# A change to a kernel

A Trainium2 kernel in raw Bass. Each change is traced through the code before it is run; then its result is given, and at the end why.

## The inputs

From the reference program:

~~~python
kernel_name = 'mk_gnn_ffn_d4_gnn_r16_95bd05'
~~~

The reference program's inputs, by name, type and shape:

~~~text
x: float32 [3125, 256]
src: int32 [50000]
dst: int32 [50000]
edge_attr_256: float32 [50000, 256]
L0_gnn_W_lin: float32 [256, 256]
L0_gnn_b_lin: float32 [256]
L0_gnn_W_gat: float32 [256, 256]
L0_gnn_attn_l: float32 [8, 32]
L0_gnn_attn_r: float32 [8, 32]
L0_gnn_gat_bias: float32 [256]
L0_ffn_router_w: float32 [32, 256]
L0_ffn_router_b: float32 [32]
L0_ffn_W1: float32 [32, 256, 64]
L0_ffn_b1: float32 [32, 64]
L0_ffn_W2: float32 [32, 64, 256]
L0_ffn_b2: float32 [32, 256]
L1_gnn_W1: float32 [256, 256]
L1_gnn_b1: float32 [256]
L1_gnn_W2: float32 [256, 256]
L1_gnn_b2: float32 [256]
L1_gnn_W3: float32 [256, 256]
L1_gnn_b3: float32 [256]
L1_gnn_W4: float32 [8, 256]
L1_gnn_b4: float32 [8]
L1_gnn_W5: float32 [8, 256]
L1_gnn_b5: float32 [8]
L1_ffn_Wr: float32 [256, 8]
L1_ffn_br: float32 [8]
L1_ffn_W1: float32 [8, 256, 512]
L1_ffn_b1: float32 [8, 512]
L1_ffn_W2: float32 [8, 512, 256]
L1_ffn_b2: float32 [8, 256]
L1_ffn_gamma: float32 [256]
L1_ffn_beta: float32 [256]
L2_gnn_W1: float32 [4, 256, 512]
L2_gnn_b1: float32 [4, 512]
L2_gnn_bn1_gamma: float32 [4, 512]
L2_gnn_bn1_beta: float32 [4, 512]
L2_gnn_W2: float32 [4, 512, 256]
L2_gnn_b2: float32 [4, 256]
L2_gnn_bn2_gamma: float32 [4, 256]
L2_gnn_bn2_beta: float32 [4, 256]
L2_ffn_Wg: float32 [256, 8]
L2_ffn_bg: float32 [8]
L2_ffn_bias: float32 [8]
L2_ffn_W1: float32 [8, 256, 512]
L2_ffn_b1: float32 [8, 512]
L2_ffn_W2: float32 [8, 512, 256]
L2_ffn_b2: float32 [8, 256]
L3_gnn_W: float32 [256, 256]
L3_gnn_att_src: float32 [8, 32]
L3_gnn_att_dst: float32 [8, 32]
L3_gnn_bias: float32 [256]
L3_gnn_ln_gamma: float32 [256]
L3_gnn_ln_beta: float32 [256]
L3_ffn_attention_mask: float32 [8, 1, 1, 256]
L3_ffn_wr: float32 [256, 1]
L3_ffn_br: float32 [1]
L3_ffn_w1: float32 [256, 1024]
L3_ffn_b1: float32 [1024]
L3_ffn_w2: float32 [1024, 256]
L3_ffn_b2: float32 [256]
~~~

## The kernel

This version passes the check below. Parts that the changes do not touch are left out, as marked.

~~~python
from contextlib import ExitStack, contextmanager
import numpy as np
import concourse.bass as bass
from concourse import mybir
F32 = mybir.dt.float32
I32 = mybir.dt.int32
U32 = mybir.dt.uint32
BF16 = mybir.dt.bfloat16
U16 = mybir.dt.uint16
ALU = mybir.AluOpType
ACT = mybir.ActivationFunctionType
AX = mybir.AxisListType
ENGINE = mybir.EngineType
N, E, D = 3125, 50000, 256
P = 125
T = N // P
EP = 128
CS = -(-E // EP)
# ... lines 19 to 21 left out
QUAD = 4
RING = 64
LOOPS = CS // RING
S = -(-(CS + T - 1) // QUAD) * QUAD
TAIL = S - LOOPS * RING
BANKS = 8
RUNS = 16
RC = -(-CS // RUNS)
C = RUNS * RC
RUN = RC * EP
# ... lines 32 to 37 left out
EH = TH * H
WINDOW = 2 * 128 - H
EDGE_COLS = 512
# ... lines 41 to 46 left out
UNIT = 5
# ... lines 48 to 50 left out
STRIP_COLS = (T + 1) * STRIP
STRIP_SLOTS = 8
# ... lines 53 to 60 stand in the diff
class Tools:
    def __init__(self, steps, loads=()):
        self.steps, self.loads = steps, loads
class Steps:
    def __init__(self, eng, sem):
        self.eng, self.sem, self.n, self.i, self.per = eng, sem, 0, None, 0
# ... lines 67 to 73 left out
    def wait(self, n=None):
# ... lines 75 to 88 left out
class Stage:
    def __init__(self, nc, g, name):
        self.nc, self.g, self.name, self.ctx, self.taken = nc, g, name, ExitStack(), []
# ... lines 92 to 97 left out
    def sb(self, name, shape, dt=F32):
        return self.ctx.enter_context(self.nc.sbuf_tensor(f"{self.name}_{name}", shape, dt))
# ... lines 100 to 105 left out
    def sems(self, name, n):
        return [self.sem(f"{name}{i}") for i in range(n)]
    def gathers(self, n, count, first=0):
        numbers = range(first, first + n)
        got = [self.g.gather_sems[i] for i in numbers], [self.g.gathered[i] for i in numbers]
        for k, i in enumerate(numbers):
            self.g.gathered[i] += 16 * (count[k] if isinstance(count, list) else count)
        return got
    def dram(self, name, shape, dt=F32):
        return self.nc.dram_tensor(f"{self.name}_{name}", shape, dt, kind="Internal").ap()
# ... lines 116 to 135 left out
    last = T // GRP - 1
# ... lines 137 to 145 left out
    last = T // GRP - 1
# ... lines 147 to 186 left out
        first = st.sb("first", [1, CS])
# ... lines 188 to 204 left out
        last = st.sb("last", [P, C])
# ... lines 206 to 223 left out
        x_in, small_in, win_in, rows_in = st.sem("x_in"), st.sem("small_in"), st.sem("win_in"), st.gathers(4, 1)[0]
        tabs_out, tabs_in, made = st.sem("tabs_out"), st.sem("tabs_in"), st.sem("made")
        spread_first, summed, dv, steps_known = st.sem("spread_first"), st.sem("summed"), st.sem("dv"), st.sem("steps_known")
# ... lines 227 to 399 left out
def norm_stats(nc, g, name, values=None):
# ... lines 401 to 428 left out
            def _(act):
                act.wait_ge(var_ready, 1)
                act.activation(sd[:], var[:], ACT.Sqrt, bias=eps[:]).then_inc(sd_ready, 1)
def sum_rows(nc, g, name, table, acc):
    with Stage(nc, g, name) as st:
        rows = st.sb("rows", [EP, RING, D])
        hot, part = hots(nc, g, st)
        landed, hot_ready, summed, added = (st.sem(n) for n in ("landed", "hot_ready", "summed", "added"))
        rows_in, before = ring_gathers(st)
        with st.block() as block:
            @block.gpsimd
            def _(pool):
                gather_chunks(pool, g, table, rows, rows_in, summed)
            @block.sync
            def _(sp):
                def quad(s, j):
                    if chunks_in(s, j):
                        wait_for_rows(sp, rows_in, before, s, j)
                        sp.sem_inc(landed, chunks_in(s, j))
                for_quads(sp, quad)
            @block.vector
            def _(v):
                v.sem_inc(added, BANKS)
                for_quads_ahead(v, lambda s, j: make_hot(v, g, hot, s, j, hot_ready),
                                lambda s, j: add_parts(nc, v, g, acc, part, D, s, j, summed, added))
            @block.tensor
            def _(pe):
                multiply_steps(nc, pe, g, hot, part, rows, D, hot_ready, added, landed, summed)
# ... lines 457 to 466 left out
        acc = st0.sb("acc", [P, T, D])
        ring = st0.sb("ring", [128, UNITS_HELD, 3, UNIT * P])
# ... lines 469 to 481 left out
                def _(sp):
                    load_layer(sp, A, 0, w1, w2, cols, w_in)
                    for q in range(UNITS_HELD):
                        load_adjacency(sp, g, adj, ring, 0, 0, q)
                    sp.wait_ge(w_in, 48)
# ... lines 487 to 503 left out
    last = T // GRP - 1
# ... lines 505 to 546 left out
        summed, turn_ready, z_done, z_out = (st.sem(n) for n in ("summed", "turn_ready", "z_done", "z_out"))
# ... lines 548 to 671 left out
        hid_ready, turned, put = (st.sem(n) for n in ("hid_ready", "turned", "put"))
# ... lines 673 to 706 left out
def to_first_edges(pool, g, ready, by, values, done):
    for t in range(T):
# ... lines 709 to 715 stand in the diff
            firsts = st.sb("firsts", [EP, C, H])
            block_in = st.sb("block_in", [EP, 4, RUNS * H])
            tp = [st.ps(f"tp{j}", [128, 512]) for j in range(4)]
            firsts_in, block_ready, turned, put, gated = (st.sem(n) for n in ("firsts_in", "block_ready", "turned", "put", "gated"))
            by_run = firsts[:].rearrange("p (r c) h -> p c r h", r=RUNS)
            with st.block() as block:
# ... lines 722 to 727 stand in the diff
                    for c in range(RC):
# ... lines 729 to 734 stand in the diff
                        pe.wait_ge(block_ready, c + 1)
                        if c >= 4:
                            pe.wait_ge(put, c - 3)
                        pe.transpose(tp[c % 4][:, 0:EP], block_in[:, c % 4, :], g.ident[0:EP, 0:EP]).then_inc(turned, 1)
                @block.vector
                def _(v):
                    v.tensor_scalar(gate[:], g.border[:], -1.0, 1.0, ALU.mult, ALU.add).then_inc(gated, 1)
                    for c in range(RC):
                        v.wait_ge(turned, c + 1)
# ... lines 744 to 751 stand in the diff
        hot = st.sb("hot", [P, AHEAD, 2, BC])
# ... lines 753 to 755 left out
        hot_ready, looked_up, picked, added, put, mixed, extra_in = (
            st.sem(n) for n in ("hot_ready", "looked_up", "picked", "added", "put", "mixed", "extra_in"))
        places_in = st.sems("places_in", LOADS)
        ring.rows_in, ring.before = ring_gathers(st)
        more = st.sb("more", [128, RUN]) if extra is not None else None
        with st.block() as block:
            @block.sync
            def _(sp):
                if extra is not None:
                    sp.dma_start(more[:], extra).then_inc(extra_in, 16)
# ... lines 766 to 772 left out
            def _(pool):
                if extra is not None:
# ... lines 775 to 780 stand in the diff
                    n, j = u // GROUP, u % GROUP
# ... lines 782 to 812 left out
            def _(pe):
# ... lines 814 to 820 left out
                def add_tiles(u):
# ... lines 822 to 825 left out
                    pe.matmul(joined[b % 2][:, 0:BC], g.of_head[0:EH, (RUNS - 1 - r) * H:(RUNS - 1 - r) * H + 128], pick[:, u % AHEAD, :],
                              start=(r == 0), stop=(r == RUNS - 1)).then_inc(added, 1)
                look_up(0)
                for u in range(UNITS_ALL):
# ... lines 830 to 836 stand in the diff
        rows = st.sb("rows", [1, 4, 128])
# ... lines 838 to 842 left out
        first = st.sb("first", [128, RUN]) if out_b is None else None
        ways = [(out_f[:], gate[:, 0:RUN], values[:])]
        ends_at = [out_f[:, RUN - 1:RUN]]
        if out_b is None:
            ends_at = [first[:, RUN - 1:RUN]]
        else:
            ways.append((out_b[:, ::-1], gate[:, RUN:0:-1], values[:, ::-1]))
# ... lines 850 to 855 stand in the diff
                for n, has in enumerate((g.has_border, g.has_border_back)):
                    if op == "max":
                        q.mark(v.tensor_scalar(gates[:, n:n + 1], has[:], -BIG, None, ALU.mult))
# ... lines 859 to 883 left out
            def _(pe):
                pe.wait_ge(ends, 1)
                for n, end in enumerate(ends_at):
                    for m, c in enumerate((end, gates[:, n:n + 1])):
                        pe.transpose(rp[0:1, (2 * n + m) * 128:(2 * n + m + 1) * 128], c, g.ident[:]).then_inc(turned, 1)
# ... lines 889 to 913 stand in the diff
                q.mark(v.scalar_tensor_tensor(logit[:], logit[:], slope, logit[:], ALU.mult, ALU.max))
            q.wait()
        def second(v, q):
# ... lines 917 to 921 left out
        def third(v, q):
            q.then(v.tensor_scalar(gate[:], g.border[:], -1.0, 1.0, ALU.mult, ALU.add))
        def fourth(v, q):
            q.then(v.tensor_tensor(fwd[:], fwd[:], bwd[:], ALU.add))
# ... lines 926 to 944 stand in the diff
                        if m >= 4:
                            pe.wait_ge(put, m - 3)
                        pe.transpose(tp[m % 4][:, 0:128], x[:, c * EP:(c + 1) * EP], g.ident[:]).then_inc(turned, 1)
                @block.vector
                def _(v):
# ... lines 950 to 953 left out
                    if mean is not None:
# ... lines 955 to 967 stand in the diff
            st.sem(n) for n in ("hot_ready", "weight_ready", "msg_ready", "summed", "added"))
        cleared = st.sem("cleared")
        if edge is not None:
            feats_t, result, kept_in = edge
            ef = st.sb("ef", [128, SLOTS, KD, EDGE_COLS])
            own = st.ps("own", [128, 512])
            ef_in = st.sems("ef_in", SLOTS)
            projected, own_put, own_out = st.sem("projected"), st.sem("own_put"), st.sem("own_out")
            ef_v = feats_t.rearrange("(k p) e -> p k e", p=128)
        with st.block() as block:
            @block.scalar
            def _(act):
# ... lines 980 to 984 left out
                for c in range(0, CS, QUAD):
# ... lines 986 to 989 left out
                    if c >= RING:
                        act.wait_ge(summed, c + n - 1 - RING + T)
                    act.activation(rows[:, c % RING:c % RING + n, D:], weight[:, c:c + n, :], ACT.Copy).then_inc(weight_ready, 1)
                if edge is not None:
                    for b in range(put, LOOPS + 1):
# ... lines 995 to 1001 stand in the diff
                def step(s, j):
                    make_hot(v, g, hot, s, j, hot_ready)
# ... lines 1004 to 1010 stand in the diff
# ... lines 1011 to 1016 left out
            def _(pe):
                def project(s, j):
# ... lines 1019 to 1023 left out
                    else:
                        pe.wait_ge(ef_in[slot], s * (16 * QUADS // SLOTS // RING) + 16 * (q // SLOTS + 1))
                        units = [(q, 0, EDGE_COLS)]
                    if q == 0:
                        pe.wait_ge(own_put, LOOPS if isinstance(s, int) else s // RING)
                    for r, lo, n in units:
                        for k in range(KD):
                            mm = pe.matmul(own[:, 0:n], g.edge_proj[:, k, (RUNS - 1 - r) * H:(RUNS - 1 - r) * H + 128], ef[:, slot, k, lo:lo + n],
                                           start=(r == 0 and k == 0), stop=(r == RUNS - 1 and k == KD - 1))
                    mm.then_inc(projected, 1)
# ... lines 1034 to 1051 stand in the diff
                    sp.dma_start(result[:, LOOPS * EDGE_COLS:], kept_in[:, LOOPS * EDGE_COLS:]).then_inc(own_out, 16)
                    sp.wait_ge(own_out, 32)
def attention_in(nc, g, name, lin, w, att, feat, ends, table, el):
    with Stage(nc, g, name) as st:
# ... lines 1056 to 1071 left out
        kept = st.sem("kept")
        (sent,), (before,) = st.gathers(1, T)
# ... lines 1074 to 1091 left out
            def _(pool):
                to_first_edges(pool, g, ends_ready, 2, ends[:, :, H:], sent)
# ... lines 1094 to 1177 left out
def gat(nc, g, A):
    norm_stats(nc, g, "gat_norm")
    with Stage(nc, g, "gat") as st0:
# ... lines 1181 to 1198 stand in the diff
            z = st.sb("z", [P, GRP, D])
# ... lines 1200 to 1202 left out
                def _(sp):
                    sp.dma_start(bias[:], spread(A["L0_gnn_gat_bias"])).then_inc(b_in, 16)
# ... lines 1205 to 1216 left out
def gat_loops(nc, g, A):
    norm_stats(nc, g, "loops_norm")
    with Stage(nc, g, "loops") as st0:
        table = st0.dram("table", (N, D))
        el = st0.sb("el", [P, 2, EH])
        ends = st0.sb("ends", [P, T, 2 * H])
        with Stage(nc, g, "loops_feat") as st:
            feat = st.sb("feat", [P, T, D])
            attention_in(nc, g, "loops_in", None, A["L3_gnn_W"],
                         [a.rearrange("h d -> (h d)") for a in (A["L3_gnn_att_src"], A["L3_gnn_att_dst"])], feat, ends, table, el)
# ... lines 1227 to 1238 stand in the diff
            own, most, edge_scale, own_scale, den = (st.sb(n, [P, T, H]) for n in ("own", "most", "edge_scale", "own_scale", "den"))
# ... lines 1240 to 1242 left out
            with st.block() as block:
                @block.sync
                def _(sp):
                    sp.dma_start(bias[:], spread(A["L3_gnn_bias"])).then_inc(b_in, 16)
                    for t in range(0, T, GRP):
                        sp.dma_start(feat[:, t:t + GRP, :], table.rearrange("(t p) d -> p t d", p=P)[:, t:t + GRP, :]).then_inc(feat_in, 16)
                @block.scalar
                def _(act):
                    act.wait_ge(before_exp, 1)
                    act.activation(edge_scale[:], edge_scale[:], ACT.Exp).then_inc(exps, 1)
                    act.activation(own_scale[:], own_scale[:], ACT.Exp).then_inc(exps, 1)
# ... lines 1254 to 1280 left out
def add_normed(nc, g, name, values, gamma, beta):
    with Stage(nc, g, name) as st:
# ... lines 1283 to 1285 left out
        with st.block() as block:
            @block.sync
            def _(sp):
                sp.dma_start(gb[:, 0, :], spread(gamma)).then_inc(c_in, 16)
                sp.dma_start(gb[:, 1, :], spread(beta)).then_inc(c_in, 16)
            @block.vector
            def _(v):
                q = Steps(v, dv)
                v.wait_ge(c_in, 32)
                with q.loop(T // GRP, GRP + 3) as i:
                    x = g.x[:, at(i, GRP), :]
                    for j in range(GRP):
                        t = i * GRP + j
                        q.mark(v.tensor_scalar(z[:, j, :], values[:, bass.ds(t, 1), 0:D].rearrange("p t d -> p (t d)"), g.mean[:, bass.ds(t, 1)],
                                               g.rstd[:, bass.ds(t, 1)], ALU.subtract, ALU.mult))
                    q.wait()
# ... lines 1302 to 1310 stand in the diff
        own_in = st.sems("own_in", RING // 2 // QUAD)
# ... lines 1312 to 1314 left out
        with st.block() as block:
            @block.scalar
            def _(act):
                for c in range(0, CS, QUAD):
                    n = min(QUAD, CS - c)
                    if c >= RING:
                        act.wait_ge(summed, c + n - 1 - RING + T)
                    act.activation(rows[:, c % RING:c % RING + n, D], mean[:, c:c + n], ACT.Copy).then_inc(msg_ready, 1)
                    for k in range(c, c + n):
                        act.wait_ge(mixed, k + 1)
# ... lines 1325 to 1345 stand in the diff
                        v.tensor_tensor(rows[:, k:k + n, 0:D], rows[:, k:k + n, 0:D], own[:, k % OWN:k % OWN + n, :], ALU.add).then_inc(mixed, n)
# ... lines 1347 to 1351 left out
            def _(pe):
                def quad(s, j):
                    for k, slot in enumerate(load_steps(nc, ENGINE.PE, g.slot_of, s + j, QUAD, RING - 1), j):
# ... lines 1355 to 1361 left out
                        pe.matmul(part[k % BANKS][:, 0:D + 1], hot[:, k % BANKS, :], rows[:, bass.ds(slot, 1), :].rearrange("p a d -> p (a d)"),
                                  start=True, stop=True).then_inc(summed, 1)
                for_quads(pe, quad)
def edge_gat(nc, g, A):
    norm_stats(nc, g, "edge_norm")
    with Stage(nc, g, "edge") as st0:
# ... lines 1368 to 1385 stand in the diff
        w1 = st.sb("w1", [128, KD, D])
# ... lines 1387 to 1393 left out
        rows = st.sb("rows", [P, T, D])
# ... lines 1395 to 1399 left out
        w_in, made, proj_done, proj_ready, dv, normed, x_turned, x_t_ready, kept, e_done, e_out, out = (
            st.sem(n) for n in ("w_in", "made", "proj_done", "proj_ready", "dv", "normed", "x_turned", "x_t_ready", "kept", "e_done", "e_out", "out"))
        (sent,), (before,) = st.gathers(1, T)
# ... lines 1403 to 1419 left out
            def _(pool):
                to_first_edges(pool, g, e_out, 1, ends[:, :, H:], sent)
# ... lines 1422 to 1493 left out
        w_in, normed, turned, x_t_ready, done, taken, own_put, alone_put, bent, x_added, dv = (
            st.sem(n) for n in ("w_in", "normed", "turned", "x_t_ready", "done", "taken", "own_put", "alone_put", "bent", "x_added", "dv"))
# ... lines 1496 to 1498 left out
            def _(sp):
                sp.dma_start(w23[:, :, 0:D], A["L1_gnn_W2_t"].rearrange("(k p) n -> p k n", p=128)).then_inc(w_in, 16)
                sp.dma_start(w23[:, :, D:], A["L1_gnn_W3_t"].rearrange("(k p) n -> p k n", p=128)).then_inc(w_in, 16)
                sp.dma_start(w1[:], A["L1_gnn_W1_t"].rearrange("(k p) n -> p k n", p=128)).then_inc(w_in, 16)
                for n, v in enumerate((A["L1_gnn_b2"], A["L1_gnn_b3"], A["L1_gnn_b1"])):
                    sp.dma_start(b[:, n, :], spread(v)).then_inc(w_in, 16)
# ... lines 1505 to 1578 left out
        w_in, normed, turned, part_ready, kept, done, out = (
            st.sem(n) for n in ("w_in", "normed", "turned", "part_ready", "kept", "done", "out"))
        with st.block() as block:
            @block.sync
            def _(sp):
                if heads is not None:
                    sp.dma_start(w[:], heads).then_inc(w_in, 16)
                    sp.dma_start(b[:], spread(bias)).then_inc(w_in, 16)
# ... lines 1587 to 1639 left out
        hid_done, hid_ready, taken, put, dv = (st.sem(n) for n in ("hid_done", "hid_ready", "taken", "put", "dv"))
# ... lines 1641 to 1700 left out
        w_in, normed, turned, turn_ready, kept, done, out = (
            st.sem(n) for n in ("w_in", "normed", "turned", "turn_ready", "kept", "done", "out"))
# ... lines 1703 to 1764 left out
        dv, waited, gap_ready, exp_ready = (st.sem(n) for n in ("dv", "waited", "gap_ready", "exp_ready"))
# ... lines 1766 to 1799 left out
                def _(act):
                    act.wait_ge(gap_ready, 1)
                    act.activation(share[:, :, 1], share[:, :, 1], ACT.Exp).then_inc(exp_ready, 1)
# ... lines 1803 to 1807 left out
        before = st.sb("before", [P, P])
# ... lines 1809 to 1811 left out
        gate = st.sb("gate", [P, experts, T])
# ... lines 1813 to 1826 left out
        made, ready, counted, dv = (st.sem(n) for n in ("made", "ready", "counted", "dv"))
        with st.block() as block:
            @block.gpsimd
            def _(pool):
                pool.iota(pid[:], pattern=[[0, 1]], base=0, channel_multiplier=1, allow_small_or_imprecise_dtypes=True).then_inc(made, 1)
                pool.iota(starts[:], pattern=[[P, T]], base=0, channel_multiplier=0, allow_small_or_imprecise_dtypes=True).then_inc(made, 1)
                pool.iota(number[:], pattern=[[BODY_TILES, SEAT_BODIES], [1, 4]], base=0, channel_multiplier=0,
                          allow_small_or_imprecise_dtypes=True).then_inc(made, 1)
                pool.memset(ones[:], 1.0).then_inc(made, 1)
# ... lines 1836 to 1899 left out
            rows = st1.sb("rows", [P, T, D])
            logit = st1.sb("logit", [P, T, experts])
# ... lines 1902 to 1912 left out
                    def _(pool):
                        for n in range(top):
                            for t in range(T):
                                pool.indirect_dma_start(out=g.seats, out_offset=bass.IndirectOffsetOnAxis(ap=seat[:, n, t:t + 1], axis=0),
                                                        in_=rows[:, t, :], in_offset=None).then_inc(sent, 16)
                    @block.sync
                    def _(sp):
                        sp.wait_ge(g.weights_in, g.weights_due)
                        sp.wait_ge(sent, before + 16 * top * T)
        expert_tiles(nc, g, f"{name}_ffn", expert_of, w1s, b1s, w2s, b2s, results, experts, hidden, HM, FB)
        seats_back(nc, g, f"{name}_back", seat, share, results, top, relu)
def expert_tiles(nc, g, name, expert_of, w1s, b1s, w2s, b2s, results, experts, hidden, HM, FB):
    BT = BODY_TILES
    with Stage(nc, g, name) as st:
        rows = st.sb("rows", [P, BT, D])
# ... lines 1928 to 1934 left out
        rows_in, y_out = st.sems("rows_in", BT), st.sems("y_out", BT)
# ... lines 1936 to 1943 left out
                def load(s, j):
                    sp.dma_start(rows[:, j:j + 1, :], by_tile[0][:, bass.ds(s + j, 1), :]).then_inc(rows_in[j], 16)
# ... lines 1946 to 2017 left out
def seats_back(nc, g, name, seat, share, results, top, relu):
    PLACES = 8
    with Stage(nc, g, name) as st:
        rows = st.sb("rows", [P, PLACES, D])
        added = st.sem("added")
        order = [(t, n) for t in range(T) for n in range(top)]
        rows_in, before = st.gathers(PLACES, [len(order[j::PLACES]) for j in range(PLACES)])
        with st.block() as block:
            @block.gpsimd
            def _(pool):
                for m, (t, n) in enumerate(order):
                    if m >= PLACES:
                        pool.wait_ge(added, m - PLACES + 1)
                    pool.indirect_dma_start(out=rows[:, m % PLACES, :], out_offset=None, in_=results,
                                            in_offset=bass.IndirectOffsetOnAxis(ap=seat[:, n, t:t + 1], axis=0)).then_inc(rows_in[m % PLACES], 16)
# ... lines 2033 to 2066 left out
            mean = st.sb("mean", [128, KD])
# ... lines 2068 to 2080 left out
            sp_ = st.ps("sp", [128, 512])
# ... lines 2082 to 2103 left out
                def _(act):
                    for n, x in enumerate((p, r, share)):
                        act.wait_ge(exp_in, n + 1)
                        act.activation(x[:], x[:], ACT.Exp).then_inc(exp_out, 1)
# ... lines 2108 to 2194 left out
        weight = st0.sb("weight", [P, T, 1])
        all_w = st0.sb("all_w", [P, N])
        y = st0.sb("y", [P, T, D])
        count = st0.sb("count", [P, 3, T])
        before = st0.sb("before", [P, P])
# ... lines 2200 to 2202 left out
            rows = st.sb("rows", [T, P])
# ... lines 2204 to 2208 left out
                def _(act):
                    act.dma_start(w1s[:], A["L3_ffn_w1"].rearrange("(k p) n -> p k n", p=128)).then_inc(w_in, 16)
                    act.dma_start(w2s[:], A["L3_ffn_w2"].rearrange("(f p) n -> p f n", p=128)).then_inc(w_in, 16)
                    act.dma_start(b1s[:], A["L3_ffn_b1_col"]).then_inc(w_in, 16)
                    act.dma_start(b2s[:], spread(A["L3_ffn_b2"])).then_inc(w_in, 16)
                    act.wait_ge(w_in, 64)
                @block.sync
                def _(sp):
                    sp.wait_ge(rows_ready, 1)
                    sp.dma_start(row_d.rearrange("(t p) -> t p", p=P), rows[:]).then_inc(row_out, 16)
                    sp.wait_ge(row_out, 16)
                    sp.dma_start(all_w[:], spread(row_d)).then_inc(row_in, 16)
                    sp.wait_ge(row_in, 16)
                @block.gpsimd
                def _(pool):
                    pool.iota(pid[:], pattern=[[0, 1]], base=0, channel_multiplier=1, allow_small_or_imprecise_dtypes=True).then_inc(made, 1)
                @block.tensor
                def _(pe):
                    pe.transpose(rp[:, 0:P], weight[:, :, 0], g.ident[0:P, 0:P]).then_inc(turned, 1)
# ... lines 2228 to 2274 left out
def chunks_in(s, j):
    if not isinstance(s, int):
# ... lines 2277 to 2283 stand in the diff
            pool.wait_ge(summed, min(c + QUAD - 1, CS - 1) - RING + T)
        pool.indirect_dma_start(out=rows[:, c % RING, 0:D], out_offset=None, in_=table,
                                in_offset=bass.IndirectOffsetOnAxis(ap=g.src_e[:, c:c + 1], axis=0),
                                ).then_inc(rows_in[c % RING // QUAD], 16)
def wait_for_rows(eng, rows_in, before, s, j):
    sem = j % RING // QUAD
    eng.wait_ge(rows_in[sem], (s + j // RING * RING) * (16 * QUAD // RING) + (before[sem] + 16 * chunks_in(s, j)))
# ... lines 2291 to 2296 left out
def add_parts(nc, v, g, acc, part, width, s, j, summed, added):
    held = len(part)
# ... lines 2299 to 2304 left out
def multiply_steps(nc, pe, g, hot, part, rows, width, hot_ready, added, ready, summed, then=None):
# ... lines 2306 to 2328 left out
def keep_source_ends(v, ready, count, ends, el, kept):
    v.wait_ge(ready, count)
    by_tile = el[:].rearrange("p k (t h) -> p k t h", h=H)
    v.memset(by_tile[:, 1, T // 2:, :], 0.0).then_inc(kept, 1)
    v.tensor_copy(by_tile[:, 0, :, :], ends[:, 0:T:2, 0:H]).then_inc(kept, 1)
    v.tensor_copy(by_tile[:, 1, 0:T // 2, :], ends[:, 1:T:2, 0:H]).then_inc(kept, 1)
    v.wait_ge(kept, 3)
class Ring:
# ... lines 2337 to 2342 stand in the diff
                                in_offset=bass.IndirectOffsetOnAxis(ap=g.src_e[:, c:c + 1], axis=0),
                                ).then_inc(ring.rows_in[c // QUAD], 16)
# ... lines 2345 to 2353 left out
def adjacency_steps(nc, g, A, lo_s, far_s, numbers, strip_of, end_of):
    J = 6
    PS = STRIP_STEPS // J
    with Stage(nc, g, "adj_steps") as st:
        first_i = st.sb("first_i", [1, CS], I32)
        first = st.sb("first", [1, CS])
# ... lines 2360 to 2373 left out
        count = st.sb("count", [EP, STRIP_COLS])
# ... lines 2375 to 2388 left out
        firsts_in, made, first_ready, spread_first, past_ready, summed, end_ready, end_turned = (
            st.sem(n) for n in ("firsts_in", "made", "first_ready", "spread_first", "past_ready", "summed", "end_ready", "end_turned"))
        steps_known, tabs_out, tabs_in, rows_ready, turned, put, dv = (
            st.sem(n) for n in ("steps_known", "tabs_out", "tabs_in", "rows_ready", "turned", "put", "dv"))
# ... lines 2393 to 2465 left out
                def keep(n, j, to):
                    v.wait_ge(turned, n * J + j + 1)
                    v.tensor_copy(to[:].rearrange("p (s j) -> p s j", j=J)[:, :, j], tp[(n * J + j) % 4][:, 0:PS]).then_inc(put, 1)
# ... lines 2469 to 2493 left out
def adjacency_counts(nc, g, adj, lo_s, far_s, numbers, strip_of, end_of):
    SETS, HALF, BODY = 4, STRIP_COLS // 2, 16
    PER_TILE, ACROSS = P // STRIP, STRIP_COLS // STRIP
    with Stage(nc, g, "adj_counts") as st:
# ... lines 2498 to 2504 left out
        put = st.sems("put", 2)
# ... lines 2506 to 2512 left out
        with st.block() as block:
# ... lines 2514 to 2542 left out
            def _(act):
                act.wait_ge(empty, 2)
                nothing = zeros[:].rearrange("p (b c) -> p b c", b=2)
                for w in range(STRIPS):
# ... lines 2547 to 2551 left out
                    held = part[:, w % SETS, :, 0:HALF]
# ... lines 2553 to 2557 left out
            def _(pool):
                for t in range(T):
                    pool.wait_ge(copied, PER_TILE * (t + 1))
                    own = tile[0:P, t % 2, t * P:(t + 1) * P]
                    pool.tensor_tensor(own, own, g.ident[0:P, 0:P], ALU.add).then_inc(mixed, 1)
            @block.sync
            def _(sp):
                for t in range(T):
                    sp.wait_ge(mixed, t + 1)
                    sp.dma_start(adj[t, :, :], tile[:, t % 2, 0:T * P]).then_inc(put[t % 2], 16)
                for n in range(2):
                    sp.wait_ge(put[n], 16 * len(range(n, T, 2)))
# ... lines 2570 to 2577 left out
def build(nc, A, out, layers):
    with ExitStack() as ctx:
# ... lines 2580 to 2586 left out
        def sb(name, shape, dt=F32):
            return ctx.enter_context(nc.sbuf_tensor(name, shape, dt))
# ... lines 2589 to 2592 left out
        g.src_e = sb("src_e", [EP, C], U32)
# ... lines 2594 to 2603 left out
        g.edge_proj = sb("edge_proj", [128, KD, WINDOW])
# ... lines 2605 to 2610 stand in the diff
        prepare(nc, g, A)
# ... lines 2612 to 2617 left out
                def _(sp):
                    out_tiles = out.rearrange("(t p) d -> p t d", p=P)
                    for t in range(0, T, GRP):
                        sp.dma_start(out_tiles[:, t:t + GRP, :], g.x[:, t:t + GRP, :]).then_inc(stored, 16)
                    sp.wait_ge(stored, 16 * (T // GRP))
# ... lines 2623 to 2635 left out
    rows = [np.concatenate(take([f"L2_gnn_{m}1{n}", f"L2_gnn_{m}2{n}"]), 2) for m, n in (("b", ""), ("bn", "_gamma"), ("bn", "_beta"))]
# ... lines 2637 to 2641 left out
    for n, rows in (("L0_ffn_b1", 64), ("L2_ffn_b1", 128), ("L3_ffn_b1", 128)):
# ... lines 2643 to 2652 left out
    A = {n: nc.dram_tensor(n + "_in", v.shape, mybir.dt.from_np(v.dtype), kind="ExternalInput").ap()
         for n, v in arrays.items()}
# ... lines 2655 to 2658 left out
~~~

## The check

Each version is built for the chip and then run in the instruction-level simulator with its race detector on. The run must end, and the outputs must be finite and agree with the reference within bounds. A version can fail by a data race, a semaphore race, a deadlock, NaN or inf, wrong values, a read of memory that it has not written, or a refusal by the build. The simulator fills memory that was never written with NaN and refuses most reads of bytes that still belong to an earlier tile. The race detector takes semaphore waits and drains, with what follows from them, as order. Queue order serves between TensorE's matmuls and transposes, except in the row-tile case below; on another engine it does not order a compute instruction's write after an earlier compute instruction's read, whatever the distance. It also counts as data races, when nothing orders them, two engines on one PSUM bank and 32-partition quadrant, reads included; two matmuls from different row tiles of one tiling mode into one bank and quadrant; and two Pool instructions in which different Q7 cores both read or both write the same 16 partitions, the cores being counted from each operand's start partition. A wait on an engine's compute instruction covers its earlier compute instructions. Most reads of SBUF or PSUM bytes last written under another tensor's name are refused, padding included.

## Change 1, to the kernel above

~~~diff
--- before.py
+++ after.py
@@ -53,8 +53,11 @@
 UNITS_HELD = T // UNIT
 BIG = 1e30
 EPS = 1e-5
+EARLY_AT = {c: m * QUAD for m, c in enumerate(range(RING, CS, 2 * QUAD))}
+EARLY_CHUNKS = [c for q in EARLY_AT for c in range(q, q + QUAD)]
 assert TAIL % QUAD == 0 and RUNS * H == 128 and RC % GRP == 0 and T % GRP == 0
 assert STRIP_STEPS >= CS + STRIPS - 1 and STRIPS <= 128
+assert EARLY_CHUNKS[-1] < CS and RING // QUAD % 2 == 0
 assert CS - LOOPS * RING < TAIL and T + 2 * QUAD < RING
 class Core:
     pass
@@ -709,7 +712,7 @@
         pool.wait_ge(ready, by * (t + 1))
         pool.indirect_dma_start(out=g.first_rows, out_offset=bass.IndirectOffsetOnAxis(ap=g.first_row[:, t:t + 1], axis=0),
                                 in_=values[:, t, :], in_offset=None).then_inc(done, 16)
-def edge_dst(nc, g, name, filled):
+def edge_dst(nc, g, name, filled, ahead):
     with Stage(nc, g, name) as st0:
         gate = st0.sb("gate", [128, RUN + 1])
         with Stage(nc, g, f"{name}_put") as st:
@@ -722,6 +725,9 @@
                 @block.sync
                 def _(sp):
                     sp.dma_start(firsts[:], g.first_rows[0:EPAD, :].rearrange("(p c) h -> p c h", p=EP)).then_inc(firsts_in, 16)
+                @block.gpsimd
+                def _(pool):
+                    ahead.gather(pool, 8)
                 @block.scalar
                 def _(act):
                     act.wait_ge(firsts_in, 16)
@@ -729,6 +735,7 @@
                         if c >= 4:
                             act.wait_ge(turned, c - 3)
                         act.activation(block_in[:, c % 4, :].rearrange("p (r h) -> p r h", h=H), by_run[:, c, :, :], ACT.Copy).then_inc(block_ready, 1)
+                    ahead.keep(act, 8)
                 @block.tensor
                 def _(pe):
                     for c in range(RC):
@@ -744,8 +751,8 @@
                         v.tensor_copy(filled[:, c * EP:(c + 1) * EP], tp[c % 4][:, 0:EP]).then_inc(put, 1)
                     v.wait_ge(gated, 1)
                     v.wait_ge(put, RC)
-        segment_scans(nc, g, f"{name}_fill", filled, gate, "add", filled, None)
-def edge_logits(nc, g, name, el, logit, table, ring, extra=None):
+        segment_scans(nc, g, f"{name}_fill", filled, gate, "add", filled, None, (ahead, 10))
+def edge_logits(nc, g, name, el, logit, table, ring, ahead, extra=None):
     UNITS_ALL, AHEAD, GROUP, LOADS = BLOCKS * RUNS, 3, 4, 3
     with Stage(nc, g, name) as st:
         places = st.sb("places", [P, LOADS, GROUP, 2, BC], BF16)
@@ -775,6 +782,10 @@
                     pool.wait_ge(extra_in, 16)
                     pool.tensor_tensor(logit[:], logit[:], more[:], ALU.add).then_inc(mixed, 1)
                 gather_first(pool, g, table, ring)
+                ahead.gather(pool, 115 if extra is not None else 125)
+            @block.scalar
+            def _(act):
+                ahead.keep(act, 115 if extra is not None else 125)
             @block.vector
             def _(v):
                 def make_hots(u):
@@ -830,7 +841,7 @@
                     if u + 1 < UNITS_ALL:
                         look_up(u + 1)
                     add_tiles(u)
-def segment_scans(nc, g, name, values, gate, op, out_f, out_b):
+def segment_scans(nc, g, name, values, gate, op, out_f, out_b, beside):
     inner, outer, empty = (ALU.add, ALU.max, -BIG) if op == "max" else (ALU.mult, ALU.add, 0.0)
     with Stage(nc, g, name) as st:
         gates = st.sb("gates", [128, 2])
@@ -850,6 +861,14 @@
             ends_at.append(out_b[:, 0:1])
         n_ways = len(ways)
         with st.block() as block:
+            @block.gpsimd
+            def _(pool):
+                ahead, count = beside
+                ahead.gather(pool, count)
+            @block.scalar
+            def _(act):
+                ahead, count = beside
+                ahead.keep(act, count)
             @block.vector
             def _(v):
                 q = Steps(v, dv)
@@ -889,25 +908,29 @@
                 pe.wait_ge(carried, 1)
                 for n in range(n_ways):
                     pe.matmul(cp[:, n:n + 1], carry[0:1, n, :], g.ones[0:1, :], start=True, stop=True).then_inc(spread_out, 1)
-def edge_weights(nc, g, name, logit, weight, slope=None, mean=None, top=False):
+def edge_weights(nc, g, name, logit, weight, ahead, slope=None, mean=None, top=False):
     with Stage(nc, g, name) as st0:
         gate = st0.sb("gate", [128, RUN + 1])
         fwd = st0.sb("fwd", [128, RUN])
         bwd = st0.sb("bwd", [128, RUN])
-        def step(tag, body):
+        def step(tag, body, count):
             with Stage(nc, g, f"{name}_{tag}") as st:
                 dv, before_exp, exps = st.sem("dv"), st.sem("before_exp"), st.sem("exps")
                 with st.block() as block:
+                    @block.gpsimd
+                    def _(pool):
+                        ahead.gather(pool, count)
                     @block.vector
                     def _(v):
                         q = Steps(v, dv)
                         body(v, q)
                         v.sem_inc(before_exp, 1)
-                    if tag == "exp":
-                        @block.scalar
-                        def _(act):
+                    @block.scalar
+                    def _(act):
+                        if tag == "exp":
                             act.wait_ge(before_exp, 1)
                             act.activation(logit[:], logit[:], ACT.Exp).then_inc(exps, 1)
+                        ahead.keep(act, count)
         def first(v, q):
             q.mark(v.tensor_scalar(gate[:], g.border[:], -BIG, None, ALU.mult))
             if slope is not None:
@@ -926,19 +949,26 @@
             q.then(v.tensor_tensor(fwd[:], fwd[:], logit[:], ALU.subtract))
             q.then(v.reciprocal(fwd[:], fwd[:]))
             q.then(v.tensor_tensor(logit[:], logit[:], fwd[:], ALU.mult))
-        step("leaky", first)
-        segment_scans(nc, g, f"{name}_max", logit, gate, "max", fwd, bwd)
-        step("exp", second)
+        step("leaky", first, 3)
+        segment_scans(nc, g, f"{name}_max", logit, gate, "max", fwd, bwd, (ahead, 15))
+        step("exp", second, 6)
         if mean is not None:
-            step("gates", third)
-            segment_scans(nc, g, f"{name}_sum", logit, gate, "add", fwd, bwd)
-            step("divide", fourth)
+            step("gates", third, 1)
+            segment_scans(nc, g, f"{name}_sum", logit, gate, "add", fwd, bwd, (ahead, 15))
+            step("divide", fourth, 12)
         with Stage(nc, g, f"{name}_turn") as st:
             tp = [st.ps(f"tp{j}", [EP, 512]) for j in range(4)]
             turned, put, dv = st.sem("turned"), st.sem("put"), st.sem("dv")
             blocks = [(x, n, c) for c in range(RC) for n, x in enumerate((logit, bwd) if top else (logit,))]
             wv = weight[:].rearrange("p (r c) w -> p c r w", r=RUNS)
             with st.block() as block:
+                @block.gpsimd
+                def _(pool):
+                    ahead.gather(pool, 8)
+                @block.scalar
+                def _(act):
+                    ahead.keep(act, 8)
+                    ahead.all_kept(act)
                 @block.tensor
                 def _(pe):
                     for m, (x, n, c) in enumerate(blocks):
@@ -955,13 +985,14 @@
                         q = Steps(v, dv)
                         q.then(v.tensor_reduce(mean[:], weight[:], AX.X, ALU.add))
                         q.then(v.tensor_scalar(mean[:], mean[:], 1.0 / H, None, ALU.mult))
-def sum_heads(nc, g, name, table, ring, weight, acc, edge=None):
+def sum_heads(nc, g, name, ring, weight, acc, ahead, edge=None):
     WH = weight.shape[2]
     PARTS_HELD = BANKS // 2 if edge is not None else BANKS
     SLOTS, LAST = 4, RUN - LOOPS * EDGE_COLS
     QUADS = RING // QUAD
+    LEAD = 5
     with Stage(nc, g, name) as st:
-        rows, rows_in, before = ring.rows, ring.rows_in, ring.before
+        rows, loaded = ring.rows, st.sems("loaded", RING // QUAD // 2)
         hot = st.sb("hot", [EP, BANKS, P])
         part = [st.ps(f"part{j}", [P, 512]) for j in range(PARTS_HELD)]
         hot_ready, weight_ready, msg_ready, summed, added = (
@@ -995,7 +1026,7 @@
                         keep_own(b)
             @block.gpsimd
             def _(pool):
-                gather_chunks(pool, g, table, rows, rows_in, summed, RING)
+                ahead.gather_rest(pool, ring, summed)
             @block.vector
             def _(v):
                 by_head = "p c (h d) -> p c h d"
@@ -1004,7 +1035,7 @@
                     n = chunks_in(s, j)
                     if n:
                         v.wait_ge(weight_ready, chunks_by(s, j + n - 1) // QUAD if n == QUAD and not isinstance(s, int) else -(-chunks_by(s, j + n - 1) // QUAD))
-                        wait_for_rows(v, rows_in, before, s, j)
+                        ahead.wait_for_rows(v, loaded, ring, s, j)
                     if n:
                         k = j % RING
                         msg = rows[:, k:k + n, 0:D].rearrange(by_head, h=H)
@@ -1034,18 +1065,24 @@
                 if edge is not None:
                     pe.sem_inc(projected, SLOTS)
                 multiply_steps(nc, pe, g, hot, part, rows, D + WH, hot_ready, added, msg_ready, summed, project if edge is not None else None)
-            if edge is not None:
-                @block.sync
-                def _(sp):
-                    with sp.Fori(0, LOOPS) as i:
-                        for q in range(QUADS):
-                            sp.wait_ge(projected, i * QUADS + q + 1)
-                            sp.dma_start(ef[:, q % SLOTS, :, :], ef_v[:, :, bass.ds(i * EDGE_COLS + q * RUN, EDGE_COLS)]).then_inc(ef_in[q % SLOTS], 16)
-                    for q in range(RUNS // 2):
-                        sp.wait_ge(projected, LOOPS * QUADS + q + 1)
+            @block.sync
+            def _(sp):
+                def load_feats(n):
+                    q = n % QUADS
+                    sp.wait_ge(projected, n + 1)
+                    if n < LOOPS * QUADS:
+                        sp.dma_start(ef[:, n % SLOTS, :, :], ef_v[:, :, n // QUADS * EDGE_COLS + q * RUN:][:, :, 0:EDGE_COLS]).then_inc(ef_in[n % SLOTS], 16)
+                    else:
                         for a in range(2):
                             lo = (2 * q + a) * RUN + LOOPS * EDGE_COLS
-                            sp.dma_start(ef[:, q % SLOTS, :, a * LAST:(a + 1) * LAST], ef_v[:, :, lo:lo + LAST]).then_inc(ef_in[q % SLOTS], 16)
+                            sp.dma_start(ef[:, n % SLOTS, :, a * LAST:(a + 1) * LAST], ef_v[:, :, lo:lo + LAST]).then_inc(ef_in[n % SLOTS], 16)
+                ahead.ready(sp, loaded, ring)
+                for n in range(LOOPS * QUADS + RUNS // 2):
+                    if edge is not None:
+                        load_feats(n)
+                    c = (n + LEAD) * QUAD
+                    ahead.load(sp, ring, c, summed, loaded)
+                if edge is not None:
                     sp.wait_ge(own_put, LOOPS)
                     sp.dma_start(result[:, 0:LOOPS * EDGE_COLS], kept_in[:, 0:LOOPS * EDGE_COLS]).then_inc(own_out, 16)
                     sp.wait_ge(own_put, LOOPS + 1)
@@ -1181,18 +1218,19 @@
         table = st0.dram("table", (N, D))
         logit = st0.sb("logit", [128, RUN])
         el = st0.sb("el", [P, 2, EH])
+        ahead = Ahead(g, st0, "gat", table)
         with Stage(nc, g, "gat_feat") as st:
             feat = st.sb("feat", [P, T, D])
             ends = st.sb("ends", [P, T, 2 * H])
             attention_in(nc, g, "gat_in", (A["L0_gnn_W_lin"], A["L0_gnn_b_lin"]), A["L0_gnn_W_gat"],
                          [a.rearrange("h d -> (h d)") for a in (A["L0_gnn_attn_l"], A["L0_gnn_attn_r"])], feat, ends, table, el)
-            edge_dst(nc, g, "gat_dst", logit)
+            edge_dst(nc, g, "gat_dst", logit, ahead)
         ring = Ring(nc, g, st0, "ring", D + H)
-        edge_logits(nc, g, "gat_logits", el, logit, table, ring)
+        edge_logits(nc, g, "gat_logits", el, logit, table, ring, ahead)
         weight = st0.sb("weight", [EP, C, H])
-        edge_weights(nc, g, "gat_weights", logit, weight, slope=0.2)
+        edge_weights(nc, g, "gat_weights", logit, weight, ahead, slope=0.2)
         acc = st0.sb("acc", [P, T, D + H])
-        sum_heads(nc, g, "gat_sum", table, ring, weight, acc, (A["edge_attr_t"], g.edge_own, logit))
+        sum_heads(nc, g, "gat_sum", ring, weight, acc, ahead, (A["edge_attr_t"], g.edge_own, logit))
         with Stage(nc, g, "gat_out") as st:
             bias = st.sb("bias", [P, D])
             share = st.sb("share", [P, T, H])
@@ -1227,12 +1265,13 @@
         ring = Ring(nc, g, st0, "ring", D + 2 * H)
         weight = st0.sb("weight", [EP, C, 2 * H])
         with Stage(nc, g, "loops_soft") as st:
+            ahead = Ahead(g, st, "loops", table)
             logit = st.sb("logit", [128, RUN])
-            edge_dst(nc, g, "loops_dst", logit)
-            edge_logits(nc, g, "loops_logits", el, logit, table, ring)
-            edge_weights(nc, g, "loops_weights", logit, weight, slope=0.2, top=True)
+            edge_dst(nc, g, "loops_dst", logit, ahead)
+            edge_logits(nc, g, "loops_logits", el, logit, table, ring, ahead)
+            edge_weights(nc, g, "loops_weights", logit, weight, ahead, slope=0.2, top=True)
         acc = st0.sb("acc", [P, T, D + 2 * H])
-        sum_heads(nc, g, "loops_sum", table, ring, weight, acc)
+        sum_heads(nc, g, "loops_sum", ring, weight, acc, ahead)
         with Stage(nc, g, "loops_join") as st:
             feat = st.sb("feat", [P, T, D])
             feat_in = st.sem("feat_in")
@@ -1302,9 +1341,9 @@
                     q.then(v.tensor_tensor(z[:], z[:], over_tiles(gb[:, 0, :]), ALU.mult))
                     q.then(v.tensor_tensor(z[:], z[:], over_tiles(gb[:, 1, :]), ALU.add))
                     q.then(v.tensor_tensor(x, x, z[:], ALU.add))
-def sum_edges(nc, g, name, table, ring, feats, mean, acc):
+def sum_edges(nc, g, name, ring, feats, mean, acc, ahead):
     with Stage(nc, g, name) as st:
-        rows, rows_in, before = ring.rows, ring.rows_in, ring.before
+        rows, loaded = ring.rows, st.sems("loaded", RING // QUAD // 2)
         own = st.sb("own", [EP, RING // 2, D])
         hot, part = hots(nc, g, st)
         hot_ready, mixed, msg_ready, summed, added = (st.sem(n) for n in ("hot_ready", "mixed", "msg_ready", "summed", "added"))
@@ -1325,21 +1364,23 @@
                         act.activation(rows[:, k % RING, 0:D], rows[:, k % RING, 0:D], ACT.Copy, scale=mean[:, k:k + 1]).then_inc(msg_ready, 1)
             @block.gpsimd
             def _(pool):
-                gather_chunks(pool, g, table, rows, rows_in, summed, RING)
+                ahead.gather_rest(pool, ring, summed)
             @block.sync
             def _(sp):
+                ahead.ready(sp, loaded, ring)
                 for c in range(0, CS, QUAD):
                     n = min(QUAD, CS - c)
                     if c >= OWN:
                         sp.wait_ge(mixed, c + n - OWN)
                     sp.dma_start(own[:, c % OWN:c % OWN + n, :], feats_v[:, c:c + n, :]).then_inc(own_in[c % OWN // QUAD], 16)
+                    ahead.load(sp, ring, c + 2 * QUAD, summed, loaded)
             @block.vector
             def _(v):
                 def step(s, j):
                     make_hot(v, g, hot, s, j, hot_ready)
                     n = chunks_in(s, j)
                     if n:
-                        wait_for_rows(v, rows_in, before, s, j)
+                        ahead.wait_for_rows(v, loaded, ring, s, j)
                         v.wait_ge(own_in[j % OWN // QUAD], s * 16 // OWN + (16 * (j // OWN) + 16))
                     if n:
                         k = j % RING
@@ -1368,18 +1409,19 @@
         table = st0.dram("table", (N, D))
         mean = st0.sb("mean", [EP, C])
         ring = Ring(nc, g, st0, "ring", D + 1)
+        ahead = Ahead(g, st0, "edge", table)
         with Stage(nc, g, "edge_soft") as st1:
             proj = st1.sb("proj", [128, KD, 2 * H])
             ends = st1.sb("ends", [P, T, 2 * H])
             el = st1.sb("el", [P, 2, EH])
             logit = st1.sb("logit", [128, RUN])
             edge_in(nc, g, A, proj, ends, table, el)
-            edge_dst(nc, g, "edge_dst", logit)
-            edge_logits(nc, g, "edge_logits", el, logit, table, ring, g.edge_own)
+            edge_dst(nc, g, "edge_dst", logit, ahead)
+            edge_logits(nc, g, "edge_logits", el, logit, table, ring, ahead, g.edge_own)
             weight = st1.sb("weight", [EP, C, H])
-            edge_weights(nc, g, "edge_weights", logit, weight, mean=mean)
+            edge_weights(nc, g, "edge_weights", logit, weight, ahead, mean=mean)
         acc = st0.sb("acc", [P, T, D + 1])
-        sum_edges(nc, g, "edge_sum", table, ring, A["edge_attr_256"], mean, acc)
+        sum_edges(nc, g, "edge_sum", ring, A["edge_attr_256"], mean, acc, ahead)
         edge_out(nc, g, A, acc)
 def edge_in(nc, g, A, proj, ends, table, el):
     with Stage(nc, g, "edge_in") as st:
@@ -2277,7 +2319,7 @@
         return QUAD
     return max(0, min(QUAD, CS - (s + j)))
 def ring_gathers(st):
-    return st.gathers(RING // QUAD, [sum(min(QUAD, CS - c) for c in range(n * QUAD, CS, RING)) for n in range(RING // QUAD)])
+    return st.gathers(RING // QUAD, [sum(min(QUAD, CS - c) for c in range(n * QUAD, CS, RING) if c not in EARLY_AT) for n in range(RING // QUAD)])
 def gather_chunks(pool, g, table, rows, rows_in, summed, first=0):
     for c in range(first, CS):
         if c >= RING and c % QUAD == 0:
@@ -2337,6 +2379,57 @@
     def __init__(self, nc, g, st, name, width):
         self.rows = st.sb(f"{name}_rows", [EP, RING, width])
         self.rows_in = self.before = None
+class Ahead:
+    HELD, FIRST, CHUNKS = 8, EARLY_AT, EARLY_CHUNKS
+    def __init__(self, g, st, name, table):
+        self.g, self.table, self.taken, self.put = g, table, 0, 0
+        self.held = st.sb(f"{name}_held", [EP, self.HELD, D])
+        counts = [len(self.CHUNKS[k::self.HELD]) for k in range(self.HELD)]
+        self.arrived, self.arrived_before = st.gathers(self.HELD, counts, 16)
+        self.kept, self.kept_before = st.gathers(self.HELD, counts, 16 + self.HELD)
+    def gather(self, pool, count):
+        for m in range(self.taken, min(self.taken + count, len(self.CHUNKS))):
+            k = m % self.HELD
+            if m >= self.HELD:
+                pool.wait_ge(self.kept[k], self.kept_before[k] + 16 * (m // self.HELD))
+            c = self.CHUNKS[m]
+            pool.indirect_dma_start(out=self.held[:, k, :], out_offset=None, in_=self.table,
+                                    in_offset=bass.IndirectOffsetOnAxis(ap=self.g.src_e[:, c:c + 1], axis=0),
+                                    ).then_inc(self.arrived[k], 16)
+            self.taken += 1
+    def keep(self, act, count):
+        for m in range(self.put, min(self.put + count, len(self.CHUNKS))):
+            k = m % self.HELD
+            act.wait_ge(self.arrived[k], self.arrived_before[k] + 16 * (m // self.HELD + 1))
+            act.dma_start(self.g.pre[m, :, :], self.held[:, k, :]).then_inc(self.kept[k], 16)
+            self.put += 1
+    def all_kept(self, eng):
+        assert self.taken == self.put == len(self.CHUNKS), (self.taken, self.put, len(self.CHUNKS))
+        for k in range(self.HELD):
+            eng.wait_ge(self.kept[k], self.kept_before[k] + 16 * len(self.CHUNKS[k::self.HELD]))
+    def ready(self, eng, loaded, ring):
+        for k in range(0, RING // QUAD, 2):
+            eng.wait_ge(ring.rows_in[k], ring.before[k] + 16 * QUAD)
+            eng.sem_inc(loaded[k // 2], 16)
+    def load(self, eng, ring, c, summed, loaded):
+        if c in self.FIRST:
+            eng.wait_ge(summed, c + QUAD - 1 - RING + T)
+            m, k = self.FIRST[c], c % RING
+            eng.dma_start(ring.rows[:, k:k + QUAD, 0:D], self.g.pre[m:m + QUAD, :, :].rearrange("c p d -> p c d")).then_inc(loaded[k // (2 * QUAD)], 16)
+    def wait_for_rows(self, eng, loaded, ring, s, j):
+        k = j % RING // QUAD
+        if k % 2 == 0:
+            eng.wait_ge(loaded[k // 2], s // RING * 16 + 16 * (1 + j // RING) if isinstance(s, int) else s * 16 // RING + 16)
+        else:
+            wait_for_rows(eng, ring.rows_in, ring.before, s, j)
+    def gather_rest(self, pool, ring, summed):
+        for q in range(RING, CS, QUAD):
+            if q not in self.FIRST:
+                pool.wait_ge(summed, min(q + QUAD - 1, CS - 1) - RING + T)
+                for c in range(q, min(q + QUAD, CS)):
+                    pool.indirect_dma_start(out=ring.rows[:, c % RING, 0:D], out_offset=None, in_=self.table,
+                                            in_offset=bass.IndirectOffsetOnAxis(ap=self.g.src_e[:, c:c + 1], axis=0),
+                                            ).then_inc(ring.rows_in[c % RING // QUAD], 16)
 def gather_first(pool, g, table, ring):
     for c in range(RING):
         pool.indirect_dma_start(out=ring.rows[:, c, 0:D], out_offset=None, in_=table,
@@ -2605,6 +2698,7 @@
         g.lookup = nc.dram_tensor("lookup", (BLOCKS * RUNS, 2, BC), BF16, kind="Internal").ap()
         g.edge_own = nc.dram_tensor("edge_own", (128, RUN), F32, kind="Internal").ap()
         g.first_rows = nc.dram_tensor("first_rows", (EPAD + N, H), F32, kind="Internal").ap()
+        g.pre = nc.dram_tensor("pre", (len(EARLY_CHUNKS), EP, D), F32, kind="Internal").ap()
         g.seats = nc.dram_tensor("seats", (SEATS, D), F32, kind="Internal").ap()
         g.mean = sb("mean", [P, T])
         g.rstd = sb("rstd", [P, T])
~~~

### Trace

1. Hunks in order.
- Constants: `EARLY_AT` and `EARLY_CHUNKS`, with an assert.
- `edge_dst`, `edge_logits`, `segment_scans` and `edge_weights`: each gains Pool `ahead.gather` and Activation `ahead.keep` streams. `edge_weights` also gains `ahead.all_kept`.
- `sum_heads` and `sum_edges`: new `loaded` semaphores, `gather_rest` on Pool, `ready` and `load` on SP, and a new row wait on Vector. The feature-load loop of `sum_heads` is unrolled.
- `gat`, `gat_loops`, `edge_gat`: create `Ahead` (SBUF `held`, 8 KiB per partition).
- `ring_gathers`: skips early quads when counting.
- Class `Ahead`, and DRAM `g.pre`.

2. Constants. CS = 391, RING = 64, LOOPS = 6, TAIL = 32. `range(64, 391, 8)` gives 64, 72, ..., 384, which is 41 quads and 164 chunks. The last is 387 < 391, so the assert holds. Within the ring these are quads 0, 2, ..., 14. The odd quads, 68 up to 388 (three chunks), stay with `gather_rest`.

3. Do the counts reach 164 before `all_kept`? For gat and loops: 8 + 10 + 125 = 143, then +3 = 146, +15 = 161, +6 capped at 164. For edge: 8 + 10 + 115 = 133, 136, 151, 157, 158, then capped at 164 in the sum scan. Both `taken` and `put` follow the same counts, so the assert in `all_kept` holds.

4. Hand-over of `held`. Gather m = 8 goes to slot 0 and waits `kept[0] >= before + 16*(8//8)`, one store. Store m = 0 waits `arrived[0] >= before + 16`. Gather m = 163 goes to slot 3 and waits for 20 stores, and slot 3 has had m = 3, ..., 155, which is 20. Each pair has its own semaphore with one DMA in flight. In `edge_dst` the first 8 gathers need no wait, so the activations ahead of `keep` cannot block them. There is no cycle here.

5. `g.pre` from write to read. `all_kept` waits for the full count of every `kept[k]` on Activation in the turn block, and the loads come in a later stage. That SP sees this depends on the end of a block, whose code is left out. The loader maps m: c = 72 gives `FIRST[72] = 4`, and pre[4:8] holds chunks 72 to 75. The index is right.

6. SP order in `sum_heads`. Trip n = 11 issues feature quad 11, then c = (11 + 5)*4 = 64 and waits `summed >= 64 + 3 - 64 + 25 = 28`. In general the wait is 4n - 16, the steps of quads 0 to n - 5, whose features SP has already loaded. The last load is c = 384 at n = 91 of 104. The unrolled column starts are n//16*512 + q*3200, as before, and tail slots n % 4 equal q % 4 because 96 is a multiple of 4. No deadlock is found on this queue.

7. Reuse of ring slots. The load of c = 64 overwrites slots 0 to 3 after `summed >= 28`, the same bound that `gather_rest` uses for its own quads. The write-after-read side is closed by that `eng.wait_ge(summed, ...)`.

8. Does Vector wait for enough of `loaded`? `ready` raises each `loaded` to 16, and every `load` adds 16. So the first lap needs 16, chunk 64 needs 32, chunk 128 needs 48, and chunk 384 needs 112. The tail: s = 384, j = 0 gives 384//64*16 + 16 = 112, correct. At j = 8 the chunk would be 392, `chunks_in` is 0 and nothing is waited for.

9. The wait for a looped `s`. The line is
`s // RING * 16 + 16 * (1 + j // RING) if isinstance(s, int) else s * 16 // RING + 16`.
The conditional covers the whole expression, so the register branch is `s * 16 // RING + 16` with no j term. For j < 64 it is right: s = 64 gives 32. For j = 64 it gives 16 at s = 0, where chunk 64 needs 32.

10. Can j reach RING with a register `s`? `step` is the look-ahead body of Vector. It uses `k = j % RING`, and the function it replaces waits with `s + j // RING * RING` and selects `j % RING // QUAD`. These terms have a purpose only if the look-ahead call passes j of 64 or more. An integer `s` is the start or the tail, where j stays below TAIL = 32 or a little over, so the overflow belongs to the looped body: the last trip of a lap makes the first quad of the next lap. The body of `for_quads_ahead` is left out, so this rests on those lines and not on its text.

11. Following that case: s = 0, j = 64 gives k = 0, even, so the wait is `loaded[0] >= 16`. `ready` has already met it. Vector then reads and rewrites `rows[:, 0:4, 0:D]` as chunks 64 to 67, while SP's DMA from `g.pre` writes the same bytes after `summed >= 28`. Does another wait order the two? `weight_ready` comes from Activation, which waits on `summed` and writes only columns `D:`. Neither that wait nor the wait on `own_in` in `sum_edges` covers completion of the load, since each is a different event. The Trainium skill's DMA page says that a DMA's data has landed only once its full semaphore increment has arrived, and here that increment is not awaited. The same recurs at every lap boundary, in all three layers.

12. Odd quads. `wait_for_rows` keeps its j term, and `ring_gathers` counts them all. Even semaphores count four gathers, matching `gather_first` and `ready`. Those stay consistent within the three attention layers.

13. `sum_rows` still calls `ring_gathers` and gathers every chunk with `gather_chunks`. If it is called, the even entries of `g.gathered` afterwards fall short of the real values, and later waits on those semaphores would pass early. Its call is not printed, so this stays a second, open risk.

14. Semaphores 16 to 31 of `g.gather_sems`: their number is set in left-out lines. `held` adds 8192 bytes; in `gat_loops` it closes with `loops_soft`, before `acc` opens. The global tiles are left out, so no total can be formed. The indirect gathers are issued from Pool and the plain stores and loads from Activation and SP, all legal for those queues. The table write must be complete before `edge_dst` now; the lines of `attention_in` that wait for it are left out.

15. Weighing. The short wait in `Ahead.wait_for_rows` is the strongest finding: the integer branch carries `j // RING` and the register branch drops it, while the code around expects j to pass RING. The forecast is a data race on the ring rows between SP's load and Vector's message multiplication, met in the first `sum_heads`. A pass remains possible if the unseen look-ahead helper never hands a looped `s` a j of 64 or more. The `sum_rows` counts, the semaphore count and the space are lesser risks.

Verdict before the run: it fails with a data race (chance of passing: 32 in 100).

### Result

The version failed with a data race.

~~~text
RaceCondition: Single-core race (core 0)
READ(loops_ring_rows) without proper synchronization with prior op WRITE(loops_ring_rows) that updates loops_sum_loaded0 to 32, but this READ only waited on loops_sum_loaded0 >= 16 since its last clear or decrement (3314 increments before that are not counted). The prior op is SDMA packets on HWDGE queue of SP (qSPDynamicHW) engines 0,1,2,3,4,5,6,7,8,9,10,11,12,13,14,15 (#970 on engine 0).
Prior Instruction I-39563 :  SP DMACopy wait:S[loops_sum_summed]>=28 out=[dt.float32@loops_ring_rows_set:[[17408, 128], [272, 4], [1, 256]]] in=[dt.float32@pre_set:[[256, 128], [32768, 4], [1, 256]]] queue=qSPDynamicHW mode=Copy oob_is_err=True cce_op=AluOpType.bypass single_packet=False ant_dge_precooked=True  update:S[loops_sum_loaded0]+=16
Current Instruction I-37739 : DVE TensorTensor out=[dt.float32@loops_ring_rows_set:[[17408, 128], [272, 4], [1, 256]]] in=[dt.float32@loops_ring_rows_set:[[17408, 128], [272, 4], [1, 256]], dt.float32@loops_ring_rows_set+256:[[17408, 128], [272, 4], [1, 8], [0, 32]]] op=AluOpType.mult  update:S[loops_sum_msg_ready]+=4
~~~

## Trying a fix

Steps 9 to 11 found it. The Vector read of `loops_ring_rows` waited for `loops_sum_loaded0 >= 16`; the SP load waiting for `summed>=28` is chunk 64, which raises it to 32. The register branch in `Ahead.wait_for_rows` needs its missing `j // RING` term, and mending it there serves both `sum_heads` and `sum_edges`.

~~~diff
--- before.py
+++ after.py
@@ -2420,5 +2420,5 @@
         k = j % RING // QUAD
         if k % 2 == 0:
-            eng.wait_ge(loaded[k // 2], s // RING * 16 + 16 * (1 + j // RING) if isinstance(s, int) else s * 16 // RING + 16)
+            eng.wait_ge(loaded[k // 2], s // RING * 16 + 16 * (1 + j // RING) if isinstance(s, int) else s * 16 // RING + 16 * (1 + j // RING))
         else:
             wait_for_rows(eng, ring.rows_in, ring.before, s, j)
~~~

At s = 0, j = 64 the wait becomes 32, and at s = 320 it becomes 112, which the load of chunk 384 supplies. That load waits only for steps of earlier quads, so no cycle shows. The first laps keep their counts and no space is added. The remaining risks are the short `ring_gathers` counts if `sum_rows` is called, and any fault behind this first one. A pass is likely. Chance of passing: 83 in 100.

The patched version passed the check.

The run confirms that the added lap term removes the reported race and exposes no deadlock; the patched version was not run on a chip. The patch cures the fault: Vector awaits the load that fills the slots, and no part of the change is given up. The forecast's "waits only for steps of earlier quads" fits the load's own wait, but with `edge`, and in `sum_edges`, SP first passes `projected` or `mixed` waits too. The `ring_gathers` counts need mending if `sum_rows` is called.

## Why change 1 failed

The deciding rule, from the Trainium skill's DMA page, is that only the full increment shows that a DMA's data has landed. Before the change Vector called the old `wait_for_rows` for every quad, and its `j // RING * RING` kept the lap term.

On a chip Vector could therefore multiply old rows, or the DMA overwrite its products; not run.

The trace in hindsight. The forecast was right; steps 9 to 11 decided it, and the runs bear out step 10's inference about the left-out `for_quads_ahead`.

Step 15, "met in the first `sum_heads`": the message names `loops_sum`, the later-defined call without `edge`. Step 11, "Neither that wait nor the wait on `own_in` in `sum_edges` covers completion of the load": SP issues chunk 64's load two trips (c = 56) before chunk 64's `own` load (c = 64) on one queue. Both loads fill 128 partitions and so use all 16 engines. The DMA page makes each engine's increment land after its earlier writes, so the full count on `own_in` covers it. "in all three layers" falls with it. Feature loads likely shield `gat_sum` alike.

Step 13's `sum_rows` doubt brought no failure, since the patched version passed with those lines as they were. The same pass shows no failure from step 14's space and semaphores.

To carry over. When a ring's wait is rewritten for a look-ahead loop, check that the branch for a looped index keeps the lap term of j, by running j = RING at s = 0 against the count the producer will have reached. Then check whether a later DMA on the same queue, spread over the same engines and already awaited to its full count, covers the gap.
